# A change to a kernel

A Trainium2 kernel in raw Bass. Each change is traced through the code before it is run; then its result is given, and at the end why.

## The inputs

From the reference program:

~~~python
kernel_name = 'mk_decoder_preln_d1_seqx_r4_3c2e36'
~~~

The reference program's inputs, by name, type and shape:

~~~text
x: float32 [8, 256, 512]
ctx_2048: float32 [8, 256, 512]
mask_BxSx4224_bf0: bool [8, 256, 1056]
L0_attn_w_qkv: float32 [512, 1536]
L0_attn_w_out: float32 [512, 512]
L0_xattn_wq: float32 [512, 512]
L0_xattn_wk: float32 [512, 512]
L0_xattn_wv: float32 [512, 512]
L0_xattn_wo: float32 [512, 512]
L0_ffn_wg: float32 [512, 8]
L0_ffn_W: float32 [8, 512, 512]
L0_ffn_b: float32 [8, 512]
~~~

## The kernel

This version passes the check below. Parts that the changes do not touch are left out, as marked.

~~~python
from contextlib import ExitStack
import concourse.bass as bass
from concourse import mybir
F32 = mybir.dt.float32
F32R = mybir.dt.float32r
BF16 = mybir.dt.bfloat16
I32 = mybir.dt.int32
U32 = mybir.dt.uint32
ALU = mybir.AluOpType
ACT = mybir.ActivationFunctionType
AX = mybir.AxisListType
P = 128
B, S, D = 8, 256, 512
DC = D // P
TB = S // P
NT = B * TB
H, HD = 16, 32
# ... lines 18 to 23 stand in the diff
def free_ap(ap, offset, dims):
    return bass.AP(tensor=ap.tensor, offset=ap.offset + offset, ap=[list(ap.ap[0])] + dims)
def wait(engine, semaphore, value):
    if not isinstance(value, int) or value > 0:
        engine.wait_ge(semaphore, value)
def batch_rows(tensor, b):
    rows = tensor[b * S:(b + 1) * S, :] if isinstance(b, int) else tensor[bass.ds(b * S, S), :]
    return rows.rearrange("(t p) n -> p t n", p=P)
def three_pass(pe_matmul, out, lhs, rhs, first=True, last=True):
    (lh, ll), (rh, rl) = lhs, rhs
    steps = [(a, b) for a, b in zip(lh, rh)] + [(a, b) for a, b in zip(lh, rl)] + [(a, b) for a, b in zip(ll, rh)]
# ... lines 35 to 41 stand in the diff
    NPROB, NPT = 4, 4
    STRIP = 352
    V_AT = {0: 0, 3: 128, 1: 192, 2: 288}
    with ExitStack() as cx:
        sb = lambda n, s, d=F32: cx.enter_context(nc.sbuf_tensor(n, s, d))
        ps = lambda n, s: cx.enter_context(nc.psum_tensor(n, s, F32))
        sem = lambda n: cx.enter_context(nc.semaphore(n))
# ... lines 49 to 57 left out
        mask = sb("mask", [P, 2 * P])
        nmax = sb("nmax", [P, H, TB])
        prob = sb("prob", [P, NPROB, 3 * P])
# ... lines 61 to 65 left out
        with ExitStack() as early:
            raw = early.enter_context(nc.sbuf_tensor("a_raw", [P, DC * 3 * D], F32))
        stack = sb("stack", [3 * HD, 2, HG, 2, GH, S], F32R)
        job_ps = [ps(f"a_job{i}", [P, D]) for i in range(2)]
        s_ps = [ps(f"a_s{i}", [P, TB, S]) for i in range(2)]
        t_ps = [ps(f"a_t{i}", [P, 4 * P]) for i in range(2)]
        o_ps = [ps(f"a_o{i}", [P, 2, S]) for i in range(2)]
        wqkv_in, wout_in, x_in, xr_in, x1_out = (sem(f"a_{n}") for n in ("wqkv_in", "wout_in", "x_in", "xr_in", "x1_out"))
        consts, tick, tick_sp = sem("a_consts"), sem("a_tick"), sem("a_tick_sp")
        w_split_hi, w_split = sem("w_split_hi"), sem("w_split")
        ln_dve, ln_rstd, xn_ready = sem("a_ln_dve"), sem("a_ln_rstd"), sem("a_xn_ready")
        job_done, job_hi, job_ev = sem("a_job_done"), sem("a_job_hi"), sem("a_job_ev")
        stacked = [sem("stacked_0"), sem("stacked_1")]
        s_done, mx_done, ex_done = sem("s_done"), sem("mx_done"), sem("ex_done")
        rinv8_done, rinv_done, t_done = sem("rinv8_done"), sem("rinv_done"), sem("t_done")
# ... lines 81 to 93 stand in the diff
        def has(j, n):
            if not isinstance(n, int):
                return True
            return n >= 1 if j in LATE else n < B if j in OWN else n < B - 1
        def number(j, n):
            return [i for i in ORDER if has(i, n)].index(j)
        def job_at(j, n):
            if not isinstance(n, int):
                return len(PROLOGUE) - len(LATE) + n * JOBS + number(j, n)
            if n < 0:
                return PROLOGUE.index(j)
            return len(PROLOGUE) + sum(has(i, m) for m in range(n) for i in ORDER) + number(j, n)
        def hi_at(j, n):
            if isinstance(n, int) and n < 0:
                return PROLOGUE.index(j)
# ... lines 109 to 115 stand in the diff
            t = slot - lag
            if isinstance(n, int) and (n < 1 if t < 0 else n >= B):
                return None
            return t % H if t < H else None
        def group_at(slot, lag, n):
            a = head_at(slot, lag, n)
            return a // HG if a is not None and a % HG == HG - 1 else None
        def groups_before(slot, lag, n):
            return n * G + (slot - lag) // HG
        def pe_job(j, n, tensor=nc.tensor):
            b, i = bank(j, n), int(j[1])
            toks = slice(i * P, (i + 1) * P)
            chunks = range(DC)
            if j[0] == "X":
                for c in chunks:
                    m = tensor.transpose(b[:, c * P:(c + 1) * P], xn[:, i, c * P:(c + 1) * P], ident[:])
            elif j[0] in "uw":
                o = 2 * D + (0 if j[0] == "u" else D // 2)
                cols = slice(o, o + D // 2)
                m = three_pass(tensor.matmul, b[:, 0:D // 2],
                               ([xt_hi[:, c, toks] for c in chunks], [xt_lo[:, c, toks] for c in chunks]),
                               ([w_hi[:, c, cols] for c in chunks], [w_lo[:, c, cols] for c in chunks]))
            elif j[0] == "y":
                m = three_pass(tensor.matmul, b[:, :],
                               ([ot_hi[:, c, toks] for c in chunks], [ot_lo[:, c, toks] for c in chunks]),
                               ([wo_hi[:, c, :] for c in chunks], [wo_lo[:, c, :] for c in chunks]))
            else:
                o = (0 if j[0] == "q" else D) + i * P
                m = three_pass(tensor.matmul, b[:, 0:S],
                               ([w_hi[:, c, o:o + P] for c in chunks], [w_lo[:, c, o:o + P] for c in chunks]),
                               ([xt_hi[:, c, :] for c in chunks], [xt_lo[:, c, :] for c in chunks]))
            m.then_inc(job_done, 1)
        def parts_of(j, n):
            b, i = bank(j, n), int(j[1])
            if j[0] == "X":
                cols = slice(i * P, (i + 1) * P)
                return [(xt_hi[:, :, cols], xt_lo[:, :, cols], b[:, :].rearrange("p (c n) -> p c n", c=DC))]
# ... lines 153 to 161 left out
            at = lambda part: qk[:, i // GH, w + part, i % GH, :]
            return [(at(0), at(1), b[:, 0:S])]
        block = cx.enter_context(nc.Block())
        @block.sync
        def _(sp):
            wv = w_qkv.rearrange("(c p) n -> c p n", p=P)
            for c in range(DC):
                sp.dma_start(raw[:, c * 3 * D:(c + 1) * 3 * D], wv[c]).then_inc(wqkv_in, 16)
            sp.wait_ge(w_split, DC)
# ... lines 171 to 176 stand in the diff
                        dst = stack[HD * r:HD * (r + 1), half, j, :, :, :].bitcast(F32)
                        src = qk[HD * j:HD * (j + 1), half, parts, :, :].bitcast(F32)
                        sp.dma_start(dst.rearrange("p w g s -> p w (g s)"),
                                     src.rearrange("p w g s -> p w (g s)")).then_inc(stacked[half], 16)
            def batch(n):
                wait(sp, job_ev, job_at("k3", n) + 1)
                sp.sem_inc(tick_sp, 1)
                wait(sp, s_done, n * H)
                stack_half(1)
                if has("k1", n):
                    wait(sp, job_ev, job_at("k1", n) + 1)
                    sp.sem_inc(tick_sp, 1)
                    wait(sp, s_done, n * H + H // 2)
                    stack_half(0)
            wait(sp, job_ev, job_at("k1", -1) + 1)
# ... lines 192 to 197 left out
        def _(pool):
            pool.dma_start(xin[:], batch_rows(x, 0)).then_inc(x_in, 16)
            pool.dma_start(xr[:], batch_rows(x, 0)).then_inc(xr_in, 16)
            nc.gpsimd.memset(ident[:], 0.0).then_inc(consts, 1)
            nc.gpsimd.memset(mask[:], 0.0).then_inc(consts, 1)
            nc.gpsimd.memset(expo[:], -0.5).then_inc(consts, 1)
            pool.wait_ge(consts, 3)
            nc.gpsimd.affine_select(out=ident[:], in_=ident[:], compare_op=ALU.not_equal, fill=1.0, base=0,
                                    pattern=[[-1, P]], channel_multiplier=1).then_inc(consts, 1)
            nc.gpsimd.affine_select(out=mask[:, P:], in_=mask[:, P:], compare_op=ALU.is_ge, fill=NEG, base=0,
# ... lines 208 to 214 left out
            def store(k, after):
                pool.wait_ge(job_ev, job_at("y1", k + 1) + 1)
                pool.dma_start(batch_rows(x1, k), xr[:]).then_inc(x1_out, 16)
# ... lines 218 to 236 left out
        def _(act):
            def evac(j, n):
                act.wait_ge(job_done, job_at(j, n) + 1)
                if j == "q0":
                    wait(act, stacked[0], (n + 1) * HALF_IN)
                if j == "q2":
                    wait(act, stacked[1], (n + 1) * HALF_IN)
                if j == "u0":
                    wait(act, av_done, n * H + H // 2 if not isinstance(n, int) or n >= 0 else 0)
                if j == "w0":
                    wait(act, av_done, n * H)
                pieces = parts_of(j, n)
                for i, (hi, _, src) in enumerate(pieces):
                    e = nc.scalar.copy(hi, src)
                e.then_inc(job_hi, 1)
            for c in range(DC):
                act.wait_ge(wqkv_in, 16 * DC)
                nc.scalar.copy(w_hi[:, c, :], raw[:, c * 3 * D:(c + 1) * 3 * D]).then_inc(w_split_hi, 1)
            for j in PROLOGUE:
                if j == "q0":
                    act.wait_ge(wout_in, 16)
                    nc.scalar.copy(wo_hi[:].rearrange("p c n -> p (c n)"), raw[:, 0:DC * D]).then_inc(w_split_hi, 1)
# ... lines 259 to 261 left out
            def slot(n, h):
                e = head_at(h, 0, n)
                if e is not None:
                    g, j = divmod(e, HG)
                    act.wait_ge(mx_done, n * H + h + 1)
                    for q, cols in ((0, slice(0, P)), (1, slice(P, 3 * P))):
                        a = nc.scalar.activation(prob[:, e % NPROB, cols], prob[:, e % NPROB, cols], ACT.Exp, scale=-1.0,
                                                 bias=nmax[:, e, q:q + 1], accum_out=rsum[:, g, q, j:j + 1])
# ... lines 270 to 274 left out
                if t is not None:
                    act.wait_ge(t_done, n * H + h - T_LAG + 1)
                    wait(act, av_done, n * H + h - T_LAG + 1 - NPT)
# ... lines 278 to 283 left out
                if g is not None:
                    if g == 0 and not (isinstance(n, int) and n < 1):
                        act.wait_ge(job_done, job_at("y1", n) + 1)
# ... lines 287 to 298 left out
        def _(pe):
            def job(j, n):
                if j == "X0":
                    pe.wait_ge(xn_ready, (n + 2) * TB)
                if j == "q0":
                    pe.wait_ge(job_ev, job_at("X1", n) + 1)
                if j == "y0":
                    pe.wait_ge(ot_done, n * G)
                wait(pe, job_ev, job_at(j, n) - 1)
                pe_job(j, n)
            pe.wait_ge(consts, 4)
            for j in PROLOGUE:
                if j == "q0":
                    pe.wait_ge(w_split, DC)
                job(j, -1)
            def slot(n, h):
                s = head_at(h, 0, n)
                if s is not None:
# ... lines 317 to 319 left out
                    wait(pe, mx_done, n * H + h - 1)
# ... lines 321 to 323 left out
                    m.then_inc(s_done, 1)
# ... lines 325 to 327 left out
                if t is not None:
                    pe.wait_ge(ex_done, n * H + h - T_LAG + 1)
                    wait(pe, pt_done, n * H + h - T_LAG - 1)
                    for o, cols in ((P, slice(2 * P, 3 * P)), (2 * P, slice(0, P)), (3 * P, slice(P, 2 * P))):
                        m = nc.tensor.transpose(t_ps[t % 2][:, o:o + P], prob[:, t % NPROB, cols], ident[:])
                    m.then_inc(t_done, 1)
                a = head_at(h, AV_LAG, n)
                if a is not None:
                    g, j = divmod(a, HG)
                    of = n if h >= AV_LAG else n - 1
                    if a == 0:
                        pe.wait_ge(job_ev, job_at("u1", of - 1) + 1)
                    if a == H // 2:
                        pe.wait_ge(job_ev, job_at("w1", of) + 1)
                    if j == 0:
                        wait(pe, on_done, groups_before(h, AV_LAG, n) - 1)
                    pe.wait_ge(pt_done, n * H + h - AV_LAG + 1)
                    at = g * STRIP + V_AT[j] - HD * j
                    keys = range(TB)
                    ranges = [slice(2 * P, 4 * P), slice(0, 2 * P)]
# ... lines 348 to 352 left out
                    if j == HG - 1:
                        pe.wait_ge(rinv_done, groups_before(h, AV_LAG, n) + 1)
                        for q in range(TB):
                            m = nc.tensor.matmul(o_ps[g % 2][:, 1, q * P:(q + 1) * P],
                                                 rinv[:, q, :, :].rearrange("p j d -> p (j d)"), ident[:],
                                                 start=True, stop=True)
                        m.then_inc(r_done, 1)
            for h in range(H):
                slot(0, h)
            with pe.Fori(1, B - 1) as n:
                for h in range(H):
                    slot(n, h)
            for h in range(H):
# ... lines 366 to 369 left out
        def _(dve):
            def norm_stats(k):
                dve.wait_ge(x_in, 16 * (k + 1))
                dve.sem_inc(tick, 1)
                for t in range(TB):
                    nc.vector.bn_stats(stats[:, t, :], xin[:, t, :]).then_inc(ln_dve, 1)
                for t in range(TB):
                    dve.wait_ge(ln_dve, k * 5 + 1 + t)
                    dve.sem_inc(tick, 1)
                    nc.vector.bn_aggr(mv[:, t, :], stats[:, t, :]).then_inc(ln_dve, 1)
                dve.wait_ge(ln_dve, k * 5 + 4)
                nc.vector.tensor_scalar(veps[:], mv[:, :, 1], EPS, None, ALU.add).then_inc(ln_dve, 1)
# ... lines 382 to 394 left out
            for c in range(DC):
                dve.wait_ge(w_split_hi, c + 1)
                nc.vector.tensor_tensor(w_lo[:, c, :], raw[:, c * 3 * D:(c + 1) * 3 * D], w_hi[:, c, :].bitcast(F32),
                                        ALU.subtract).then_inc(w_split, 1)
            for j in PROLOGUE:
                if j == "q0":
                    dve.wait_ge(w_split_hi, DC + 1)
                    nc.vector.tensor_tensor(wo_lo[:].rearrange("p c n -> p (c n)"), raw[:, 0:DC * D],
                                            wo_hi[:].bitcast(F32).rearrange("p c n -> p (c n)"),
                                            ALU.subtract).then_inc(w_split, 1)
                if j == "u0":
# ... lines 406 to 422 stand in the diff
                    if isinstance(of, int) and of < 0:
                        continue
                    if j in LATE:
                        dve.wait_ge(job_done, job_at(j, of) + 1)
                        dve.wait_ge(xr_in, 16 * of)
                        xt = xr[:, int(j[1]), :]
# ... lines 429 to 434 stand in the diff
                    nc.vector.tensor_tensor(pt_lo[:, t % NPT, P:], t_ps[t % 2][:, P:],
                                            pt_hi[:, t % NPT, P:].bitcast(F32), ALU.subtract).then_inc(pt_done, 1)
                g = group_at(h, ON_LAG, n)
                if g is not None:
# ... lines 439 to 441 left out
                if g is not None:
# ... lines 443 to 446 left out
                if g is not None:
# ... lines 448 to 451 left out
                    wait(dve, ot_done, before)
                    nc.vector.tensor_copy(rinv[:], free_ap(rinv8[:, g, :, :], 0, [[HG, TB], [1, HG], [0, HD]]))\
                        .then_inc(rinv_done, 1)
                if head_at(h, 0, n) is not None and (not isinstance(n, int) or n < B - 1):
# ... lines 456 to 459 left out
            for h in range(H):
                slot(0, h)
            with dve.Fori(1, B - 1) as n:
                for h in range(H):
                    slot(n, h)
            for h in range(H):
# ... lines 466 to 472 stand in the diff
    KC = KEYS // P
# ... lines 474 to 480 stand in the diff
        xin, xr, cin = sb("xin", [P, TB, D]), sb("xr", [P, TB, D]), sb("cin", [P, TB, D])
        xn, x2_sb, xn3_sb = sb("xn", [P, TB, D]), sb("x2_sb", [P, TB, D]), sb("xn3_sb", [P, TB, D])
# ... lines 483 to 488 left out
        smax, nmax, rsum, rinv = sb("smax", [P, TB]), sb("nmax", [P, TB]), sb("rsum", [P, TB]), sb("rinv", [P, TB])
        prob = sb("prob", [P, TB, KEYS])
        pt_hi, pt_lo = sb("pt_hi", [P, KC, S], F32R), sb("pt_lo", [P, KC, S], F32R)
# ... lines 492 to 498 stand in the diff
        ln3_dve, ln3_rstd, xn3_ready = sem("ln3_dve"), sem("ln3_rstd"), sem("xn3_ready")
        job_done, job_hi, job_ev = sem("job_done"), sem("job_hi"), sem("job_ev")
        c_hi, c_split = sem("c_hi"), sem("c_split")
        max_done, mx_done, ex_done, rinv_done = sem("max_done"), sem("mx_done"), sem("ex_done"), sem("rinv_done")
        ORDER = ("X0 X1 s0 s1 C0 C1 q0 q1 p0 p1 q2 q3 o0 o1 o2 o3 k0 y0 y1 k1 k2 k3 v0 Y0 Y1 v1 l0 l1").split()
        FRONT = "XCqkv"
        LAST = [j for j in ORDER if j[0] not in FRONT]
        PROLOGUE = ("wq0 wq1 wq2 wq3 X0 X1 C0 C1 q0 q1 wk0 wk1 q2 q3 wk2 wk3 k0 k1 wv0 wv1 k2 k3 wv2 wv3 v0 wo0 wo1 v1 wo2 wo3").split()
        ev_jobs = lambda js: [j for j in js if j[0] != "s"]
        hi_jobs = lambda js: [j for j in js if j[0] not in "syYl"]
        def order(n):
            return ORDER if not isinstance(n, int) or n < B - 1 else LAST
        def count(j, n, kind):
            if isinstance(n, int) and n < 0:
                return kind(PROLOGUE).index(j)
            return len(kind(PROLOGUE)) + n * len(kind(ORDER)) + kind(order(n)).index(j)
        done_at = lambda j, n: count(j, n, list) + 1
        ev_at = lambda j, n: count(j, n, ev_jobs) + 1
        hi_at = lambda j, n: count(j, n, hi_jobs) + 1
        def bank(j, n):
            if isinstance(n, int) and n < 0:
                return ring[PROLOGUE.index(j) % RING]
            return ring[(len(PROLOGUE) + order(n).index(j)) % RING]
        assert len(ORDER) % RING == 0
        def parts_of(j, n):
            b, i = bank(j, n), int(j[-1])
            toks = slice(i * P, (i + 1) * P)
# ... lines 526 to 534 left out
                    "o": lambda: (ot_hi[:, i, :], ot_lo[:, i, :], b[:, 0:S])}[j[0]]()
        block = cx.enter_context(nc.Block())
        @block.sync
# ... lines 538 to 547 stand in the diff
            sp.dma_start(xin[:], batch_rows(x1, 1)).then_inc(x_in, 16)
# ... lines 549 to 554 stand in the diff
                    sp.dma_start(xin[:], batch_rows(x1, n + 2)).then_inc(x_in, 16)
                    sp.wait_ge(c_split, n + 2)
                    sp.wait_ge(job_done, done_at("C1", n))
                    sp.dma_start(cin[:], batch_rows(ctx, n + 2)).then_inc(c_in, 16)
                sp.wait_ge(job_ev, ev_at("y1", n))
                sp.dma_start(batch_rows(x2n[:, 0:D], n), x2_sb[:]).then_inc(x2_out, 16)
                if more:
                    sp.dma_start(xr[:], batch_rows(x1, n + 1)).then_inc(xr_in, 16)
                sp.wait_ge(xn3_ready, (n + 1) * TB)
                sp.dma_start(batch_rows(x2n[:, D:], n), xn3_sb[:]).then_inc(xn3_out, 16)
# ... lines 565 to 589 left out
        def _(act):
            def hi_part(j, n):
                act.wait_ge(job_done, done_at(j, n))
# ... lines 593 to 597 left out
            for j in PROLOGUE:
# ... lines 599 to 601 left out
            def batch(n):
                for j in order(n):
                    if j[0] == "s":
                        q = int(j[1])
                        act.wait_ge(mx_done, n * TB + q + 1)
                        nc.scalar.activation(prob[:, q, :], bank(j, n)[:, :], ACT.Exp, scale=scale,
                                             bias=nmax[:, q:q + 1], accum_out=rsum[:, q:q + 1]).then_inc(ex_done, 1)
                    if j in hi_jobs(order(n)):
                        hi_part(j, n)
                    if j == "o3" and order(n) is ORDER:
# ... lines 612 to 617 left out
        def _(pe):
            def wait_bank(j, n):
                if isinstance(n, int) and n < 0:
                    before, of = PROLOGUE.index(j) - RING, -1
                    if before < 0:
                        return
                    last = PROLOGUE[before]
                else:
                    before = order(n).index(j) - RING
                    if before >= 0:
                        last, of = order(n)[before], n
                    elif isinstance(n, int) and n == 0:
# ... lines 630 to 636 left out
            def job(j, n):
# ... lines 638 to 640 left out
                rows = slice(i * P, (i + 1) * P)
                chunks = range(DC)
                if j[0] == "w":
                    if i == 0:
                        pe.wait_ge(w_in["qkvo".index(j[1])], 16)
                    for c in chunks:
                        m = nc.tensor.transpose(b[:, c * P:(c + 1) * P], raw["qkvo".index(j[1])][:, c, rows], ident[:])
# ... lines 648 to 657 left out
                elif j[0] in "qk":
                    if j == "q0":
                        pe.wait_ge(job_ev, ev_at("X1", n))
# ... lines 661 to 671 left out
                elif j[0] == "s":
                    if i == 0:
                        pe.wait_ge(job_ev, ev_at("k3", n - 1))
# ... lines 675 to 702 left out
                m.then_inc(job_done, 1)
# ... lines 704 to 714 left out
        def _(dve):
            def norm_stats(which, k, src, done):
                for t in range(TB):
                    nc.vector.bn_stats(stats[:, which, t, :], src[:, t, :]).then_inc(done, 1)
                for t in range(TB):
                    dve.wait_ge(done, k * 5 + 1 + t)
                    dve.sem_inc(tick, 1)
                    nc.vector.bn_aggr(mv[:, which, t, :], stats[:, which, t, :]).then_inc(done, 1)
                dve.wait_ge(done, k * 5 + 4)
                nc.vector.tensor_scalar(veps[:, which, :], mv[:, which, :, 1], EPS, None, ALU.add).then_inc(done, 1)
# ... lines 725 to 728 left out
            def ln2_stats(k):
                dve.wait_ge(x_in, 16 * (k + 1))
                dve.sem_inc(tick, 1)
# ... lines 732 to 745 left out
            for j in PROLOGUE:
# ... lines 747 to 751 left out
            def batch(n):
                for j in order(n):
                    if j[0] == "s":
                        q = int(j[1])
                        dve.wait_ge(job_done, done_at(j, n))
                        dve.sem_inc(tick, 1)
                        nc.vector.tensor_reduce(smax[:, q:q + 1], bank(j, n)[:, :], AX.X, ALU.max).then_inc(max_done, 1)
                        dve.wait_ge(max_done, n * TB + q + 1)
                        nc.vector.tensor_scalar(nmax[:, q:q + 1], smax[:, q:q + 1], -scale, None, ALU.mult)\
                            .then_inc(mx_done, 1)
                    elif j[0] == "y":
                        i = int(j[1])
                        if i == 0:
                            dve.wait_ge(xr_in, 16 * (n + 1))
                            wait(dve, x2_out, 16 * n)
                            dve.wait_ge(rinv_done, n + 1)
                        dve.wait_ge(job_done, done_at(j, n))
                        nc.vector.scalar_tensor_tensor(x2_sb[:, i, :], bank(j, n)[:, :], rinv[:, i:i + 1], xr[:, i, :],
                                                       ALU.mult, ALU.add).then_inc(job_ev, 1)
                    elif j[0] == "Y":
                        dve.wait_ge(job_done, done_at(j, n))
                        nc.vector.tensor_copy(xt3[:, :, int(j[1]) * P:(int(j[1]) + 1) * P],
                                              bank(j, n)[:, :].rearrange("p (c n) -> p c n", c=DC)).then_inc(job_ev, 1)
                    elif j[0] == "l":
                        dve.wait_ge(job_done, done_at(j, n))
                        nc.vector.tensor_copy(logits[:, bass.ds(n * TB + int(j[1]), 1), :],
# ... lines 778 to 780 left out
                    if j == "o3" and order(n) is ORDER:
# ... lines 782 to 784 left out
                    if j == "y1":
                        dve.wait_ge(job_ev, ev_at("y1", n))
                        dve.sem_inc(tick, 1)
                        norm_stats(1, n, x2_sb, ln3_dve)
                    if j == ("k1" if order(n) is ORDER else "y1"):
                        wait(dve, xn3_out, 16 * n)
                        dve.wait_ge(ln3_rstd, n + 1)
                        norm_apply(1, xn3_sb, x2_sb, xn3_ready)
                    if j in ("k3", "v1") and (not isinstance(n, int) or n < B - 2):
                        (ln2_stats if j == "k3" else ln2_apply)(n + 2)
            batch(0)
            with dve.Fori(1, B - 2) as n:
# ... lines 797 to 823 stand in the diff
        best, onehot = sb("best", [P, NT]), sb("onehot", [P, NT, E], BF16)
        before, ones = sb("before", [P, P], BF16), sb("ones", [P, P], BF16)
        full_i, full = sb("full_i", [P, NT], I32), sb("full", [P, NT])
        upto = sb("upto", [P, E, E])
        block_i, block_no = sb("block_i", [P, BLOCKS], I32), sb("block_no", [P, BLOCKS])
        number = sb("number", [P, E])
        over, blocks = sb("over", [P, E, NT]), sb("blocks", [P, E])
        cum, end, start = sb("cum", [P, E, E]), sb("end", [P, E]), sb("start", [P, E])
        past, owner, owner_i = sb("past", [P, BLOCKS, E]), sb("owner", [P, BLOCKS]), sb("owner_i", [P, BLOCKS], I32)
        place, slot, slot_i = sb("place", [P, NT, E]), sb("slot", [P, NT]), sb("slot_i", [P, NT], U32)
        entry = sb("entry", [P, NT, 2], I32)
        unused = sb("unused", [P, BLOCKS, 2], I32)
        tab = sb("tab", [P, BLOCKS + AHEAD, 2], I32)
        gather_no, scatter_no = sb("gather_no", [P, RX, 1], U32), sb("scatter_no", [P, RX, 1], U32)
        route_ps = cx.enter_context(nc.psum_tensor("c_route", [P, 2, NT * E], F32))
# ... lines 839 to 850 stand in the diff
        y_done, bias_done, fin_done = sem("y_done"), sem("bias_done"), sem("fin_done")
        block = cx.enter_context(nc.Block())
        CONSTS_INIT, CONSTS = 8, 13
        def blocks_loop(engine, step):
            for k in range(FIRST):
                step(0, k)
            with engine.Fori(0, (BLOCKS - FIRST) // RX) as i:
                for k in range(FIRST, FIRST + RX):
                    step(i, k)
        def number_of(i, k):
            return i * RX + k
        def turn(i, k):
            return i + k // RX
        def column(t, i, k, c):
            return t[:, k, c:c + 1] if isinstance(i, int) else t[:, bass.ds(i * RX + k, 1), c]
# ... lines 866 to 874 stand in the diff
                if e == 1:
                    sp.dma_start(bias_sb[:], bass.AP(tensor=bias.tensor, offset=bias.offset, ap=[[0, P], [1, E * D]]))\
                        .then_inc(bias_in, 16)
            sp.wait_ge(entries_in, 16 * NT)
            rows_of = table.rearrange("(j p) c -> p j c", p=P)
            for (a, b), s in zip(TABLE_PARTS, tab_in):
                sp.dma_start(tab[:, a:b, :], rows_of[:, a:b, :]).then_inc(s, 16)
        @block.gpsimd
        def _(pool):
            nc.gpsimd.memset(unused[:], 0).then_inc(consts, 1)
            pool.wait_ge(consts, 1)
            nc.gpsimd.iota(unused[:, :, 0], pattern=[[P, BLOCKS]], base=N, channel_multiplier=1).then_inc(consts, 1)
# ... lines 887 to 890 left out
            nc.gpsimd.memset(tab[:, BLOCKS:, :], 0).then_inc(consts, 1)
# ... lines 892 to 894 left out
                                    pattern=[[1, P]], channel_multiplier=-1).then_inc(consts, 1)
            nc.gpsimd.affine_select(out=upto[:], in_=upto[:], compare_op=ALU.is_ge, fill=0.0, base=0,
                                    pattern=[[1, E], [-1, E]], channel_multiplier=0).then_inc(consts, 1)
# ... lines 898 to 916 stand in the diff
                                        bounds_check=N - 1, oob_is_err=False).then_inc(rows_in[k % RX], 16)
            def scatter(i, k):
                m = number_of(i, k)
                pool.wait_ge(fin_done, m + 1)
# ... lines 921 to 927 stand in the diff
                if k >= BEHIND:
                    scatter(i, k - BEHIND)
            blocks_loop(pool, step)
            for m in range(BLOCKS - BEHIND, BLOCKS):
                scatter(0, m)
            for k in range(BLOCKS - RX, BLOCKS):
                pool.wait_ge(out_done[k % RX], 16 * (turn(0, k) + 1))
        @block.scalar
        def _(act):
            act.wait_ge(diff_done, 1)
            nc.scalar.activation(ex[:], diff[:], ACT.Exp).then_inc(ex_done, 1)
            for e in range(E):
                for c in range(DC):
                    i = e * DC + c
                    act.wait_ge(w_done, i + 1)
                    nc.scalar.copy(wt_hi[:, c, e * D:(e + 1) * D], ring[i % RING][:, :]).then_inc(w_hi_done, 1)
            def gather_numbers(i, k):
# ... lines 945 to 954 stand in the diff
            act.wait_ge(consts, CONSTS)
            for m in range(AHEAD):
                gather_numbers(0, m)
            def step(i, k):
                m = number_of(i, k)
                act.wait_ge(t_done, m + 1)
# ... lines 961 to 965 left out
            scatter_numbers(0, BLOCKS - 1)
        @block.tensor
        def _(pe):
# ... lines 969 to 980 stand in the diff
            pe.wait_ge(consts, CONSTS)
            pe.wait_ge(onehot_done, 1)
            flat = onehot[:].rearrange("p t e -> p (t e)")
# ... lines 984 to 988 left out
            for i in range(DC, W_JOBS):
                w_job(i)
            pe.wait_ge(owner_done, 1)
            pe.wait_ge(w_split, W_JOBS)
            def transposes(i, k):
                m = number_of(i, k)
                pe.wait_ge(rows_in[k % RX], (turn(i, k) + 1) * 16)
                if k >= 2:
                    pe.wait_ge(xt_done, m - 1)
                for c in range(DC):
                    t = nc.tensor.transpose(t_ps[k % 2][:, c * P:(c + 1) * P],
                                            rows[:, k % RX, D + c * P:D + (c + 1) * P], ident[:])
                t.then_inc(t_done, 1)
            def product(i, k):
                m = number_of(i, k)
                e = pe.value_load(owner_i[0:1, bass.ds(m, 1)] if not isinstance(m, int) else owner_i[0:1, m:m + 1],
                                  min_val=0, max_val=E - 1)
# ... lines 1006 to 1008 left out
                y = three_pass(nc.tensor.matmul, y_ps[k % 2][:, :],
                               ([xt_hi[:, k % 2, c * P:(c + 1) * P] for c in range(DC)],
                                [xt_lo[:, k % 2, c * P:(c + 1) * P] for c in range(DC)]),
                               ([wt_hi[:, c, bass.ds(e * D, D)] for c in range(DC)],
                                [wt_lo[:, c, bass.ds(e * D, D)] for c in range(DC)]))
# ... lines 1014 to 1019 left out
            product(0, BLOCKS - 1)
        @block.vector
        def _(dve):
# ... lines 1023 to 1030 left out
            then(nc.vector.tensor_reduce(lmax[:], logits[:], AX.X, ALU.max))
            nc.vector.tensor_tensor(diff[:], logits[:], over_e(lmax[:]), ALU.subtract).then_inc(diff_done, 1)
            then(nc.vector.tensor_tensor(eq[:], logits[:], over_e(lmax[:]), ALU.is_equal))
# ... lines 1034 to 1037 left out
            then(nc.vector.tensor_reduce(gsum[:], ex[:], AX.X, ALU.add))
            nc.vector.reciprocal(entry[:, :, 1].bitcast(F32), gsum[:]).then_inc(entry_done, 1)
# ... lines 1040 to 1043 left out
            then(nc.vector.tensor_reduce(number[:], free_ap(route_ps[:, 1, :], 0, [[1, E], [E, NT]]), AX.X, ALU.add))
            then(nc.vector.tensor_tensor(over[:], free_ap(number[:], 0, [[1, E], [0, NT]]),
                                         free_ap(full[:], 0, [[0, E], [1, NT]]), ALU.is_gt))
            then(nc.vector.tensor_reduce(blocks[:], over[:], AX.X, ALU.add))
            then(nc.vector.tensor_tensor(cum[:], upto[:], free_ap(blocks[:], 0, [[0, E], [1, E]]), ALU.mult))
            then(nc.vector.tensor_reduce(end[:], cum[:], AX.X, ALU.add))
            then(nc.vector.tensor_tensor(start[:], end[:], blocks[:], ALU.subtract))
            then(nc.vector.tensor_scalar(start[:], start[:], float(P), None, ALU.mult))
            then(nc.vector.tensor_tensor(place[:], route_ps[:, 0, :].rearrange("p (t e) -> p t e", e=E),
                                         over_t(start[:]), ALU.add))
            then(nc.vector.tensor_tensor(place[:], place[:], onehot[:], ALU.mult))
            then(nc.vector.tensor_reduce(slot[:], place[:], AX.X, ALU.add))
            nc.vector.tensor_copy(slot_i[:], slot[:]).then_inc(slot_done, 1)
            then(nc.vector.tensor_tensor(past[:], free_ap(end[:], 0, [[0, BLOCKS], [1, E]]),
                                         free_ap(block_no[:], 0, [[1, BLOCKS], [0, E]]), ALU.is_le))
            then(nc.vector.tensor_reduce(owner[:], past[:], AX.X, ALU.add))
            nc.vector.tensor_scalar(owner_i[:], owner[:], float(E - 1), None, ALU.min).then_inc(owner_done, 1)
            for i in range(W_JOBS):
                e, c = divmod(i, DC)
                dve.wait_ge(w_hi_done, i + 1)
                nc.vector.tensor_tensor(wt_lo[:, c, e * D:(e + 1) * D], ring[i % RING][:, :],
                                        wt_hi[:, c, e * D:(e + 1) * D].bitcast(F32), ALU.subtract).then_inc(w_split, 1)
            dve.wait_ge(bias_in, 16)
            dve.wait_ge(owner_done, 1)
            def finish(i, k):
# ... lines 1069 to 1082 stand in the diff
                dve.wait_ge(xt_hi_done, m + 1)
                nc.vector.tensor_tensor(xt_lo[:, k % 2, :], t_ps[k % 2][:, :], xt_hi[:, k % 2, :].bitcast(F32),
                                        ALU.subtract).then_inc(xt_done, 1)
# ... lines 1086 to 1088 left out
            finish(0, BLOCKS - 1)
def program(nc, x, ctx, w_qkv, w_out, wq, wk, wv, wo, wg, w, bias, out):
    with ExitStack() as cx:
        ident = cx.enter_context(nc.sbuf_tensor("ident", [P, P], F32))
        logits = cx.enter_context(nc.sbuf_tensor("logits", [P, NT, E], F32))
# ... lines 1094 to 1102 stand in the diff
    import numpy as np
    from concourse.bass_utils import run_bass_kernel_spmd
    rows = lambda t: np.ascontiguousarray(np.asarray(t).reshape(B * S, D))
    arrays = {"x": rows(x), "ctx": rows(ctx_2048), "w_qkv": L0_attn_w_qkv, "w_out": L0_attn_w_out, "wq": L0_xattn_wq,
              "wk": L0_xattn_wk, "wv": L0_xattn_wv, "wo": L0_xattn_wo, "wg": L0_ffn_wg, "w": L0_ffn_W,
              "bias": L0_ffn_b}
# ... lines 1109 to 1116 left out
~~~

## The check

Each version is built for the chip and then run in the instruction-level simulator with its race detector on. The run must end, and the outputs must be finite and agree with the reference within bounds. A version can fail by a data race, a semaphore race, a deadlock, NaN or inf, wrong values, a read of memory that it has not written, or a refusal by the build. The simulator fills memory that was never written with NaN and refuses most reads of bytes that still belong to an earlier tile.

## Change 1, to the kernel above

~~~diff
--- before.py
+++ after.py
@@ -18,6 +18,7 @@
 HG = P // HD
 G = H // HG
 E = 8
+STAGED = 3
 EPS = 1e-5
 NEG = -1e10
 BIG = 3e38
@@ -35,7 +36,7 @@
     for i, (a, b) in enumerate(steps):
         ins = pe_matmul(out, a, b, start=first and i == 0, stop=last and i == len(steps) - 1)
     return ins
-def self_attention(nc, ident, x, w_qkv, w_out, x1):
+def self_attention(nc, ident, x, w_qkv, w_out, x1, stage, stage_in, next_weights):
     scale = float(HD) ** -0.5
     GH = G // 2
     HALF_IN = 16 * 3 * HG
@@ -81,13 +82,13 @@
         pt_hi_done, pt_done = sem("pt_hi_done"), sem("pt_done")
         av_done, r_done, rs_done = sem("av_done"), sem("r_done"), sem("rs_done")
         on_done, ot_hi_done, ot_done = sem("on_done"), sem("ot_hi_done"), sem("ot_done")
-        SLOTS = {0: ["q3"], 1: ["k3"], 4: ["w0"], 5: ["w1", "X0"], 6: ["X1"], 7: ["y0", "q0"], 8: ["y1", "k0"],
-                 9: ["q1"], 10: ["k1"], 12: ["u0"], 13: ["u1"], 14: ["q2"], 15: ["k2"]}
+        SLOTS = {0: ["q3"], 1: ["k3"], 4: ["w0"], 5: ["w1", "X0"], 6: ["X1"], 7: ["q0", "y0"], 8: ["y1"], 9: ["k0"],
+                 10: ["q1"], 11: ["k1"], 12: ["u0"], 13: ["u1"], 14: ["q2"], 15: ["k2"]}
         OWN, LATE = ("q3", "k3", "w0", "w1"), ("y0", "y1")
         ORDER = [j for s in sorted(SLOTS) for j in SLOTS[s]]
         PROLOGUE = [j for j in ORDER if j not in OWN + LATE]
         JOBS, HI_JOBS = len(ORDER), len(ORDER) - len(LATE)
-        assert JOBS % 2 == 0 and len(PROLOGUE) % 2 == 0
+        assert JOBS % 2 == 0
         T_LAG, LO_LAG, RINV_LAG, AV_LAG, R_LAG, ON_LAG, OT_LAG = 2, 3, 3, 4, 5, 6, 7
         LO_JOB_LAG = 1
         EPILOGUE_SLOTS = 10
@@ -109,7 +110,7 @@
             order = [i for i in ORDER if has(i, n) and i not in LATE]
             return len(PROLOGUE) + n * HI_JOBS + order.index(j)
         def bank(j, n):
-            return job_ps[(PROLOGUE.index(j) if isinstance(n, int) and n < 0 else number(j, n)) % 2]
+            return job_ps[(job_at(j, n) if isinstance(n, int) else len(PROLOGUE) - len(LATE) + number(j, n)) % 2]
         def jobs_of(slot, n):
             return [j for j in SLOTS.get(slot, []) if has(j, n)]
         def head_at(slot, lag, n):
@@ -171,6 +172,8 @@
             sp.dma_start(raw[:, 0:DC * D].rearrange("p (c n) -> p c n", c=DC),
                          w_out.rearrange("(c p) n -> p c n", p=P)).then_inc(wout_in, 16)
             sp.wait_ge(w_split, DC + 1)
+            for i, w in enumerate(next_weights):
+                sp.dma_start(stage[:, i, :, :], w.rearrange("(c p) n -> p c n", p=P)).then_inc(stage_in[i], 16)
             def stack_half(half):
                 for r, parts in enumerate((slice(0, 3, 2), slice(1, 3), slice(0, 4, 3))):
                     for j in range(HG):
@@ -406,17 +409,6 @@
                     dve.wait_ge(consts, CONSTS)
                 evac(j, -1)
             def slot(n, h):
-                s = head_at(h, 0, n)
-                if s is not None:
-                    dve.wait_ge(s_done, n * H + h + 1)
-                    wait(dve, t_done, n * H + h - NPROB + 1)
-                    dve.sem_inc(tick, 1)
-                    for q, cols in ((0, slice(0, P)), (1, slice(P, 3 * P))):
-                        m = nc.vector.tensor_tensor_reduce(
-                            out=prob[:, s % NPROB, cols], in0=s_ps[s % 2][:, q, 0:P * (q + 1)],
-                            in1=mask[:, P * (1 - q):], scale=-scale, scalar=BIG, op0=ALU.add, op1=ALU.min,
-                            accum_out=nmax[:, s, q:q + 1])
-                    m.then_inc(mx_done, 1)
                 before = h - LO_JOB_LAG
                 for j in jobs_of(before, n) if before >= 0 else jobs_of(H + before, n - 1 if isinstance(n, int) else n):
                     of = n if before >= 0 else n - 1
@@ -429,6 +421,17 @@
                         nc.vector.tensor_tensor(xt, bank(j, of)[:, :], xt, ALU.add).then_inc(job_ev, 1)
                     else:
                         evac(j, of)
+                s = head_at(h, 0, n)
+                if s is not None:
+                    dve.wait_ge(s_done, n * H + h + 1)
+                    wait(dve, t_done, n * H + h - NPROB + 1)
+                    dve.sem_inc(tick, 1)
+                    for q, cols in ((0, slice(0, P)), (1, slice(P, 3 * P))):
+                        m = nc.vector.tensor_tensor_reduce(
+                            out=prob[:, s % NPROB, cols], in0=s_ps[s % 2][:, q, 0:P * (q + 1)],
+                            in1=mask[:, P * (1 - q):], scale=-scale, scalar=BIG, op0=ALU.add, op1=ALU.min,
+                            accum_out=nmax[:, s, q:q + 1])
+                    m.then_inc(mx_done, 1)
                 t = head_at(h, LO_LAG, n)
                 if t is not None:
                     dve.wait_ge(pt_hi_done, n * H + h - LO_LAG + 1)
@@ -466,7 +469,7 @@
                 slot(B - 1, h)
             for h in range(EPILOGUE_SLOTS):
                 slot(B, h)
-def cross_attention(nc, ident, logits, x1, ctx, wq, wk, wv, wo, wg, x2n):
+def cross_attention(nc, ident, logits, x1, ctx, wo, wg, x2n, stage, stage_in, w, expert_in):
     scale = float(D) ** -0.5
     RING = 7
     KEYS = 2 * S
@@ -474,7 +477,7 @@
     with ExitStack() as cx:
         sb = lambda n, s, d=F32: cx.enter_context(nc.sbuf_tensor("b_" + n, s, d))
         sem = lambda n: cx.enter_context(nc.semaphore("b_" + n))
-        raw = [sb(f"raw_{n}", [P, DC, D]) for n in "qkvo"]
+        raw = [stage[:, i, :, :] for i in range(STAGED)] + [sb("raw_o", [P, DC, D])]
         wt_hi = {n: sb(f"w{n}t_hi", [P, DC, D], F32R) for n in "qkvo"}
         wt_lo = {n: sb(f"w{n}t_lo", [P, DC, D], F32R) for n in "qkvo"}
         wg_sb = sb("wg", [P, DC, E])
@@ -492,7 +495,7 @@
         ot_hi, ot_lo = sb("ot_hi", [P, DC, S], F32R), sb("ot_lo", [P, DC, S], F32R)
         xt3 = sb("xt3", [P, DC, S])
         ring = [cx.enter_context(nc.psum_tensor(f"b_bank{i}", [P, D], F32)) for i in range(RING)]
-        w_in = [sem(f"w{n}_in") for n in "qkvo"]
+        w_in = stage_in + [sem("wo_in")]
         wg_in, x_in, xr_in, c_in, x2_out, xn3_out = (sem(n) for n in ("wg_in", "x_in", "xr_in", "c_in", "x2_out", "xn3_out"))
         consts, tick = sem("consts"), sem("tick")
         ln_dve, ln_rstd, xn_ready = sem("ln_dve"), sem("ln_rstd"), sem("xn_ready")
@@ -538,10 +541,8 @@
         def _(sp):
             chunks = lambda t: t.rearrange("(c p) n -> p c n", p=P)
             sp.dma_start(xin[:], batch_rows(x1, 0)).then_inc(x_in, 16)
-            sp.dma_start(raw[0][:], chunks(wq)).then_inc(w_in[0], 16)
             sp.dma_start(cin[:], batch_rows(ctx, 0)).then_inc(c_in, 16)
-            for r, w, s in zip(raw[1:], (wk, wv, wo), w_in[1:]):
-                sp.dma_start(r[:], chunks(w)).then_inc(s, 16)
+            sp.dma_start(raw[3][:], chunks(wo)).then_inc(w_in[3], 16)
             sp.dma_start(xr[:], batch_rows(x1, 0)).then_inc(xr_in, 16)
             sp.dma_start(wg_sb[:], chunks(wg)).then_inc(wg_in, 16)
             sp.wait_ge(xn_ready, TB)
@@ -549,6 +550,9 @@
             sp.wait_ge(c_split, 1)
             sp.wait_ge(job_done, done_at("C1", -1))
             sp.dma_start(cin[:], batch_rows(ctx, 1)).then_inc(c_in, 16)
+            for i, n in enumerate("qkv"):
+                sp.wait_ge(job_done, done_at(f"w{n}3", -1))
+                sp.dma_start(stage[:, i, :, :], w[i].rearrange("(c p) h -> p c h", p=P)).then_inc(expert_in[i], 16)
             def batch(n, more, load):
                 if load:
                     sp.wait_ge(xn_ready, (n + 2) * TB)
@@ -797,27 +801,28 @@
                 batch(n)
             batch(B - 2)
             batch(B - 1)
-def mixture_of_experts(nc, ident, logits, x2n, w, bias, table, out):
+def mixture_of_experts(nc, ident, logits, x2n, w, bias, table, out, stage, expert_in):
     N = B * S
     BLOCKS = NT + E - 1
     AHEAD = 2
     BEHIND = 3
-    RX = 4
-    FIRST = BEHIND + RX
-    RAWS = 3
+    RX = 6
+    FIRST = 5
+    YB = 3
     RING = 7
     W_JOBS = E * DC
-    assert (BLOCKS - FIRST) % RX == 0
+    assert (BLOCKS - FIRST) % RX == 0 and RX % YB == 0 and FIRST > YB and RX > BEHIND
+    assert STAGED * DC * D == RX * 2 * D
     TABLE_PARTS = [(0, 4), (4, 12), (12, BLOCKS)]
     with ExitStack() as cx:
         sb = lambda n, s, d=F32: cx.enter_context(nc.sbuf_tensor("c_" + n, s, d))
         sem = lambda n: cx.enter_context(nc.semaphore("c_" + n))
         wt_hi, wt_lo = sb("wt_hi", [P, DC, E * D], F32R), sb("wt_lo", [P, DC, E * D], F32R)
-        raw = [sb(f"raw{i}", [P, DC, D]) for i in range(RAWS)]
+        raw = [stage[:, i, :, :] for i in range(STAGED)]
         bias_sb = sb("bias", [P, E * D])
-        rows = sb("rows", [P, RX, 2 * D])
+        rows = stage[:].rearrange("p e c h -> p (e c h)").rearrange("p (r n) -> p r n", r=RX)
         xt_hi, xt_lo = sb("xt_hi", [P, 2, D], F32R), sb("xt_lo", [P, 2, D], F32R)
-        y_sb = sb("y_sb", [P, 2, D])
+        y_sb = sb("y_sb", [P, YB, D])
         lmax, diff, eq = sb("lmax", [P, NT]), sb("diff", [P, NT, E]), sb("eq", [P, NT, E])
         ex, gsum = sb("ex", [P, NT, E]), sb("gsum", [P, NT])
         rank_i, rank = sb("rank_i", [P, E], I32), sb("rank", [P, E])
@@ -839,12 +844,12 @@
         ring = [cx.enter_context(nc.psum_tensor(f"c_bank{i}", [P, D], F32)) for i in range(RING)]
         t_ps, y_ps = ring[0:2], ring[2:4]
         bias_in, init_in, entries_in = sem("bias_in"), sem("init_in"), sem("entries_in")
-        w_in = [sem(f"w_in{i}") for i in range(RAWS)]
+        w_in = expert_in
         rows_in, out_done = [sem(f"rows_in{i}") for i in range(RX)], [sem(f"out_done{i}") for i in range(RX)]
         tab_in = [sem(f"tab_in{i}") for i in range(len(TABLE_PARTS))]
         consts, route, diff_done, ex_done = sem("consts"), sem("route"), sem("diff_done"), sem("ex_done")
         onehot_done, ranks_done, entry_done, slot_done = sem("onehot_done"), sem("ranks_done"), sem("entry_done"), sem("slot_done")
-        owner_done, tick_act, tick_pool = sem("owner_done"), sem("tick_act"), sem("tick_pool")
+        owner_done, tick_pool = sem("owner_done"), sem("tick_pool")
         w_done, w_hi_done, w_split = sem("w_done"), sem("w_hi_done"), sem("w_split")
         gather_no_done, scatter_no_done = sem("gather_no_done"), sem("scatter_no_done")
         t_done, xt_hi_done, xt_done = sem("t_done"), sem("xt_hi_done"), sem("xt_done")
@@ -866,9 +871,9 @@
         @block.sync
         def _(sp):
             for e in range(E):
-                if e >= RAWS:
-                    sp.wait_ge(w_split, (e - RAWS + 1) * DC)
-                sp.dma_start(raw[e % RAWS][:], w[e].rearrange("(c p) h -> p c h", p=P)).then_inc(w_in[e % RAWS], 16)
+                if e >= STAGED:
+                    sp.wait_ge(w_done, (e - STAGED + 1) * DC)
+                    sp.dma_start(raw[e % STAGED], w[e].rearrange("(c p) h -> p c h", p=P)).then_inc(w_in[e % STAGED], 16)
                 if e == 0:
                     sp.wait_ge(consts, CONSTS_INIT)
                     sp.dma_start(table.rearrange("(j p) c -> p j c", p=P), unused[:]).then_inc(init_in, 16)
@@ -898,19 +903,17 @@
             nc.gpsimd.iota(full_i[:], pattern=[[P, NT]], base=0, channel_multiplier=0).then_inc(consts, 1)
             nc.gpsimd.iota(block_i[:], pattern=[[1, BLOCKS]], base=0, channel_multiplier=0).then_inc(consts, 1)
             nc.gpsimd.iota(entry[:, :, 0], pattern=[[P, NT]], base=0, channel_multiplier=1).then_inc(consts, 1)
-            nc.gpsimd.memset(rows[:], 0.0).then_inc(entry_done, 1)
-            pool.wait_ge(entry_done, 2)
+            pool.wait_ge(entry_done, 1)
             pool.wait_ge(consts, CONSTS)
             pool.wait_ge(slot_done, 1)
             pool.wait_ge(init_in, 16)
             for t in range(NT):
                 pool.indirect_dma_start(table, bass.IndirectOffsetOnAxis(ap=slot_i[:, t:t + 1], axis=0),
                                         entry[:, t, :], None).then_inc(entries_in, 16)
+            pool.wait_ge(w_done, W_JOBS)
             def gather(i, k):
                 m = number_of(i, k)
                 pool.wait_ge(gather_no_done, m + 1)
-                if k >= RX:
-                    pool.wait_ge(fin_done, m - RX + 1)
                 pool.sem_inc(tick_pool, 1)
                 pool.indirect_dma_start(rows[:, k % RX, :], None, x2n,
                                         bass.IndirectOffsetOnAxis(ap=gather_no[:, k % RX, :], axis=0),
@@ -921,7 +924,7 @@
                 pool.wait_ge(scatter_no_done, m + 1)
                 pool.sem_inc(tick_pool, 1)
                 pool.indirect_dma_start(out, bass.IndirectOffsetOnAxis(ap=scatter_no[:, k % RX, :], axis=0),
-                                        y_sb[:, k % 2, :], None, bounds_check=N - 1, oob_is_err=False)\
+                                        y_sb[:, k % YB, :], None, bounds_check=N - 1, oob_is_err=False)\
                     .then_inc(out_done[k % RX], 16)
             def step(i, k):
                 gather(i, k)
@@ -945,10 +948,6 @@
                 m = number_of(i, k)
                 nc.scalar.copy(gather_no[:, k % RX, :], column(tab, i, k, 0)).then_inc(gather_no_done, 1)
             def scatter_numbers(i, k):
-                m = number_of(i, k)
-                if k >= RX:
-                    act.wait_ge(out_done[k % RX], 16 * turn(i, k))
-                    act.sem_inc(tick_act, 1)
                 nc.scalar.copy(scatter_no[:, k % RX, :], column(tab, i, k, 0)).then_inc(scatter_no_done, 1)
             for s in tab_in:
                 act.wait_ge(s, 16)
@@ -969,12 +968,12 @@
             def w_job(i):
                 e, c = divmod(i, DC)
                 if c == 0:
-                    pe.wait_ge(w_in[e % RAWS], 16 * (e // RAWS + 1))
+                    pe.wait_ge(w_in[e % STAGED], 16 * (e // STAGED + 1))
                 if i >= RING:
                     pe.wait_ge(w_split, i - RING + 1)
                 for o in range(DC):
                     m = nc.tensor.transpose(ring[i % RING][:, o * P:(o + 1) * P],
-                                            raw[e % RAWS][:, o, c * P:(c + 1) * P], ident[:])
+                                            raw[e % STAGED][:, o, c * P:(c + 1) * P], ident[:])
                 m.then_inc(w_done, 1)
             for i in range(DC):
                 w_job(i)
@@ -1069,14 +1068,14 @@
                 m = number_of(i, k)
                 e = dve.value_load(owner_i[0:1, bass.ds(m, 1)] if not isinstance(m, int) else owner_i[0:1, m:m + 1],
                                    min_val=0, max_val=E - 1)
-                if k >= 2:
-                    dve.wait_ge(out_done[(k - 2) % RX], (turn(i, k - 2) + 1) * 16)
+                if k >= YB:
+                    dve.wait_ge(out_done[(k - YB) % RX], (turn(i, k - YB) + 1) * 16)
                 dve.wait_ge(y_done, m + 1)
-                nc.vector.tensor_tensor(y_sb[:, k % 2, :], y_ps[k % 2][:, :], bias_sb[:, bass.ds(e * D, D)], ALU.add)\
+                nc.vector.tensor_tensor(y_sb[:, k % YB, :], y_ps[k % 2][:, :], bias_sb[:, bass.ds(e * D, D)], ALU.add)\
                     .then_inc(bias_done, 1)
                 dve.wait_ge(bias_done, m + 1)
                 gate = column(tab, i, k, 1).bitcast(F32)
-                nc.vector.scalar_tensor_tensor(y_sb[:, k % 2, :], y_sb[:, k % 2, :], gate, rows[:, k % RX, 0:D],
+                nc.vector.scalar_tensor_tensor(y_sb[:, k % YB, :], y_sb[:, k % YB, :], gate, rows[:, k % RX, 0:D],
                                                ALU.mult, ALU.add).then_inc(fin_done, 1)
             def step(i, k):
                 m = number_of(i, k)
@@ -1094,9 +1093,12 @@
         x1 = nc.dram_tensor("x1", [B * S, D], F32).ap()
         x2n = nc.dram_tensor("x2n", [B * S, 2 * D], F32).ap()
         table = nc.dram_tensor("slots", [P * (NT + E - 1), 2], I32).ap()
-        self_attention(nc, ident, x, w_qkv, w_out, x1)
-        cross_attention(nc, ident, logits, x1, ctx, wq, wk, wv, wo, wg, x2n)
-        mixture_of_experts(nc, ident, logits, x2n, w, bias, table, out)
+        stage = cx.enter_context(nc.sbuf_tensor("stage", [P, STAGED, DC, D], F32))
+        stage_in = [cx.enter_context(nc.semaphore(f"stage_in{i}")) for i in range(STAGED)]
+        expert_in = [cx.enter_context(nc.semaphore(f"expert_in{i}")) for i in range(STAGED)]
+        self_attention(nc, ident, x, w_qkv, w_out, x1, stage, stage_in, (wq, wk, wv))
+        cross_attention(nc, ident, logits, x1, ctx, wo, wg, x2n, stage, stage_in, w, expert_in)
+        mixture_of_experts(nc, ident, logits, x2n, w, bias, table, out, stage, expert_in)
 def kernel(x, ctx_2048, mask_BxSx4224_bf0, L0_attn_w_qkv, L0_attn_w_out, L0_xattn_wq, L0_xattn_wk, L0_xattn_wv,
            L0_xattn_wo, L0_ffn_wg, L0_ffn_W, L0_ffn_b):
     import concourse.bacc as bacc
~~~

### Trace

1. The diff, in order.
 - Self-attention: `STAGED = 3`; new arguments `stage`, `stage_in`, `next_weights`; SLOTS moves q0 ahead of y0 and shifts k0, q1, k1 by one slot; the prologue parity assert goes; `bank` uses `job_at`; SP loads wq, wk, wv into `stage`; DVE evacuates jobs before the mask/max op.
 - Cross-attention: `raw[0:3]` become `stage`; SP loads experts 0 to 2 over it.
 - Experts: RX 4 to 6, FIRST 7 to 5, three `y_sb` slots; `raw` and `rows` become views of `stage`; the raw reload waits on `w_done`; the rows memset goes; the `fin_done` wait in `gather` and the `out_done` wait in `scatter_numbers` go.
 - Program: allocates `stage` and six semaphores.

2. Job numbers. ORDER is q3 k3 w0 w1 X0 X1 q0 y0 y1 k0 q1 k1 u0 u1 q2 k2, 16 jobs; PROLOGUE has 10. For n=0, without y0 and y1, numbers run 10 to 23; n=1 starts at 24, and the loop formula gives 10-2+16=24. Bank parity is then 8+number, independent of n. Batch 7 starts at 24+96=120 and batch 8's y0 is 126. `wait(pe, job_ev, job_at(j, n) - 1)` means that the job two places back, on the same bank, is evacuated. The removed assert guarded a formula no longer used, and 10 is even anyway.

3. Moved jobs. y0 needs `ot_done` n*G; head 15 with OT_LAG 7 lands at slot 6, before slot 7. q0 needs X1, issued in slot 6 and evacuated by DVE in slot 7. The ot overwrite for group 0 starts at slot 9 and waits for y1 of slot 8. The q0 evacuation still waits `stacked[0]`, and SP still stacks half 0 after k1. These dependencies point backward.

4. Can DVE, now evacuating first, deadlock? In slot h it needs the PE job and the ScalarE hi part of slot h-1. PE's score in h-1 waits `mx_done` for h-3, and ScalarE's exp in h-1 needs max h-1, which DVE issued in its previous slot. The ScalarE line placing its evacuation is left out. With same-slot placement there is no cycle, and no printed line shows another placement.

5. Stage lifetime. SP issues three loads with one `stage_in` each; PE waits 16 before each weight's transposes. In cross-attention `sp.wait_ge(job_done, done_at(f"w{n}3", -1))` covers the last of the four transposes reading that slice, then `expert_in[i]` reaches 16. For e=3, SP waits `w_done` 4, expert 0's four jobs; PE waits 16*(3//3+1)=32. For e=7 SP waits 20, covering expert 4 in the same slot 1, and PE waits 48. The hi/lo split reads PSUM, not `raw`, so `w_done` suffices.

6. Who writes `rows` without the memset? `pool.wait_ge(w_done, W_JOBS)` puts the gathers after all 32 transposes. The stage bytes are then finite expert weights, 3*4*512 = 6*1024 elements. A row skipped by the bounds check keeps finite data, and its scatter is skipped as well. `entry_done` loses one increment and its wait falls to 1.

7. The block loop. BLOCKS=23, so (23-5)/6=3 trips, m = 5..10, 11..16, 17..22. 6 is divisible by 3 and by 2, so y_sb, xt and PSUM parities hold. Finish in the loop takes k=4..9: for k=4, i=1 (m=10), `out_done[1]` must reach 32, the second use of slot 1 by block 7. For k=9, `out_done[0]` must reach (i+2)*16, block 6i+6. The final waits are 48 for block 17 and 64 for block 18. All match.

8. `gather` without `fin_done`. Gather m follows scatter m-4 on the pool, which waited `fin_done` m-3. The row slot's previous user is m-6, needing m-5. At m=6, scatter 2 waited 3 and block 0 needs 1. Covered, as finish reads rows last.

9. `gather_no` slot: gather_numbers(m+2) follows `t_done` m+1, hence `rows_in` of m, long past the gather of m-4.

10. `scatter_no` without `out_done`. ScalarE appears to write block s-1 in step s, since the tail calls `scatter_numbers(0, BLOCKS - 1)`. `t_done` s+1 implies gather s, which follows scatter s-4, hence finish s-4, which waited `out_done` of s-7: exactly the previous user. The tail write, block 22 after step 22, needs block 16 yet inherits only finish 18 and so block 15. The remaining order is that scatter 16 was issued on the pool queue before gather 22, whose `rows_in` was awaited. The Trainium skill's DMA page says SWDGE descriptors are computed by the Q7 cores, so the offsets may be consumed at generation; its same page denies general order across engines. This is a thin margin of one block, and whether it counts as a race depends on when the offset read is held to end.

11. Space in self-attention, in bytes per partition: stage 24576, w 49152, wo 16384, stack 32768, qk 16384, xin/xr/xn 12288, xt 8192, ot 8192, prob 6144, pt 16384, and V strips about 22528 if hi and lo are both [P, 2, 1408]. That is 212992 before the small tiles, against the roughly 208 KiB the Trainium skill's SBUF page gives. Several of these allocations are left out, as are any aliasing and the scratch setting, so the total is an estimate rather than a proof of refusal. The experts phase shrinks: rows disappear (16 KiB) and y_sb grows by 2 KiB.

12. Operand legality: `raw` and `rows` are SBUF views with 128 partitions in dim 0, plain free-dim splits; engines are unchanged. `w_in` lists keep one semaphore per slot, and a reload comes only after the previous count was consumed.

13. Weighing. The counts, banks and stage handovers close. Two doubts remain: the tail write of `scatter_no` against scatter 16, a possible race, and the tight self-attention space, a possible refusal that would come first. Neither is certain from the printed lines. The riskiest new access is the gather into `stage`, closed by `pool.wait_ge(w_done, W_JOBS)`. The forecast is a pass, with moderate confidence.

Verdict before the run: it passes the check (chance of passing: 62 in 100).

### Result

The version was refused by the build.

~~~text
AssertionError: ran out of SBUF while allocating tensor stack (dt.float32r[96, 2, 4, 2, 2, 256]); need 32768B, have 28960B (base=200384, top=229344)
  line 1116, in kernel: program(nc, *args, out)
  line 1099, in program: self_attention(nc, ident, x, w_qkv, w_out, x1, stage, stage_in, (wq, wk, wv))
  line 69, in self_attention: stack = sb("stack", [3 * HD, 2, HG, 2, GH, S], F32R)
  line 47, in <lambda>: sb = lambda n, s, d=F32: cx.enter_context(nc.sbuf_tensor(n, s, d))
~~~

## Trying a fix

Step 11 found this space fault: `stack` needs 32768 bytes, only 28960 remain above base 200384, and the new `stage` accounts for the 3808-byte shortage. A repair must free 3808; putting the 6144-byte `prob` in the wv slice does, if wv loads after self-attention.

~~~diff
--- before.py
+++ after.py
@@ -59,5 +59,6 @@
         mask = sb("mask", [P, 2 * P])
         nmax = sb("nmax", [P, H, TB])
-        prob = sb("prob", [P, NPROB, 3 * P])
+        prob = stage[:, STAGED - 1, :, :].rearrange("p c n -> p (c n)")[:, 0:NPROB * 3 * P]\
+            .rearrange("p (k n) -> p k n", k=NPROB)
         rsum, rinv8 = sb("rsum", [P, G, TB, HG]), sb("rinv8", [P, G, TB, HG])
         rinv = sb("rinv", [P, TB, HG, HD])
@@ -470,5 +471,5 @@
             for h in range(EPILOGUE_SLOTS):
                 slot(B, h)
-def cross_attention(nc, ident, logits, x1, ctx, wo, wg, x2n, stage, stage_in, w, expert_in):
+def cross_attention(nc, ident, logits, x1, ctx, wv, wo, wg, x2n, stage, stage_in, w, expert_in):
     scale = float(D) ** -0.5
     RING = 7
@@ -543,4 +544,5 @@
             sp.dma_start(xin[:], batch_rows(x1, 0)).then_inc(x_in, 16)
             sp.dma_start(cin[:], batch_rows(ctx, 0)).then_inc(c_in, 16)
+            sp.dma_start(raw[2], chunks(wv)).then_inc(w_in[2], 16)
             sp.dma_start(raw[3][:], chunks(wo)).then_inc(w_in[3], 16)
             sp.dma_start(xr[:], batch_rows(x1, 0)).then_inc(xr_in, 16)
@@ -1097,6 +1099,6 @@
         stage_in = [cx.enter_context(nc.semaphore(f"stage_in{i}")) for i in range(STAGED)]
         expert_in = [cx.enter_context(nc.semaphore(f"expert_in{i}")) for i in range(STAGED)]
-        self_attention(nc, ident, x, w_qkv, w_out, x1, stage, stage_in, (wq, wk, wv))
-        cross_attention(nc, ident, logits, x1, ctx, wo, wg, x2n, stage, stage_in, w, expert_in)
+        self_attention(nc, ident, x, w_qkv, w_out, x1, stage, stage_in, (wq, wk))
+        cross_attention(nc, ident, logits, x1, ctx, wv, wo, wg, x2n, stage, stage_in, w, expert_in)
         mixture_of_experts(nc, ident, logits, x2n, w, bias, table, out, stage, expert_in)
 def kernel(x, ctx_2048, mask_BxSx4224_bf0, L0_attn_w_qkv, L0_attn_w_out, L0_xattn_wq, L0_xattn_wk, L0_xattn_wv,
~~~

The base should fall to 194240 and `stack` end at 227008, below 229344. `prob` takes 1536 of the 2048 elements of slice 2, which no self-attention load writes now. Cross-attention refills it after the block ends, and `stage_in[2]` still reaches 16. The risks are a left-out use of `prob` that needs a tensor handle, and the tail write of `scatter_no`, which the refusal hid. A pass is likelier than not. Chance of passing: 72 in 100.

The patched version passed the check.

The pass confirms that every allocation now fits and that wv, loaded in cross-attention, arrives in time; the patched version was not run on a chip. The patch cures the fault by putting `prob` in the third slice. It gives up loading wv during self-attention. Allocating that slice in `program` only after the self-attention call would free 8192 bytes instead, but `rows` views all three slices as one tensor and would have to be split. As the run tested all hunks together, it proves none alone.

## Why change 1 failed

Tensors live at one time must fit together in a partition, and one allocated in an outer scope counts in every phase that it spans; the allocator's message applies this rule. Before the change nothing of `stage` lay below the self-attention tensors, so 53536 B were free at this point. The closed `early` scope also let the last tensor start where `a_raw` had been.

On a chip. The build refuses this version, so no program exists and nothing reaches a chip.

The trace in hindsight. Step 11 reached the right place and dropped the result. Its items do add up to 212992 B, which is exactly the 208 KiB it took from the Trainium skill's SBUF page, before the small tiles. The printed `mask` (1024 B), `ident` (512 B) and `logits` (512 B) already push that estimate over. Instead of adding them, the step called the total an estimate, and step 13 forecast a pass.

The allocator's top is only 32 B under 224 KiB, not 208 KiB; the base likely already includes the 16 KiB scratch, which the message does not show.

Step 10's doubt about the last `scatter_numbers(0, BLOCKS - 1)` could not be tested by the refused build. The patched version leaves that order as it was and passed, so the check found no race there. Step 4 closed its deadlock question on an assumed placement of ScalarE's evacuation; the patched version keeps the reordered slot, and its run ended.

To carry over. When a change allocates a buffer in an outer scope so that it lives through an earlier phase, add its bytes to that phase's largest set of live tensors, down to the small tiles. Treat a sum that already equals the limit as a refusal until the rest is counted.
